# A change to a kernel

A Trainium2 kernel in raw Bass. Each change is traced through the code before it is run; then its result is given, and at the end why.

## The inputs

The reference program's inputs, by name, type and shape:

~~~text
x: float32 [4, 512, 512]
ctx_1024: float32 [4, 512, 256]
mask_BxS2_bf1: bool [4, 512]
L0_xattn_Wq: float32 [128, 256]
L0_xattn_bq: float32 [128]
L0_xattn_Wk: float32 [128, 256]
L0_xattn_bk: float32 [128]
L0_ffn_gate_w: float32 [8, 512]
L0_ffn_expert_fc1: float32 [8, 352, 512]
L0_ffn_expert_fc2: float32 [8, 352, 512]
L0_ffn_expert_proj: float32 [8, 512, 352]
L0_ffn_shared_fc1: float32 [1408, 512]
L0_ffn_shared_fc2: float32 [1408, 512]
L0_ffn_shared_proj: float32 [512, 1408]
L0_ffn_shared_gate_w: float32 [1, 512]
L1_xattn_Wq: float32 [512, 2048]
L1_xattn_Wk: float32 [256, 1024]
L1_xattn_Wv: float32 [256, 1024]
L1_xattn_Wo: float32 [2048, 512]
L1_ffn_SU_ug: float32 [512]
L1_ffn_SU_dp: float32 [2048]
L1_ffn_Wscale_ug: float32 [4096]
L1_ffn_Wscale_dp: float32 [512]
L1_ffn_W_up: float32 [2048, 512]
L1_ffn_W_gate: float32 [2048, 512]
L1_ffn_W_down: float32 [512, 2048]
~~~

## The kernel

This version passes the check below. Parts that the changes do not touch are left out, as marked.

~~~python
from contextlib import ExitStack
import numpy as np
import concourse.bass as bass
from concourse import mybir
F32 = mybir.dt.float32
F32R = mybir.dt.float32r
U8 = mybir.dt.uint8
I32 = mybir.dt.int32
ALU = mybir.AluOpType
ACT = mybir.ActivationFunctionType
AX = mybir.AxisListType
P = 128
B, S, C = 4, 512, 512
# ... lines 14 to 16 left out
TT = S // P
KC = C // P
KV = CV // P
D = 128
E, F_MOE, F_SHARED = 8, 352, 1408
RG = E + 2
# ... lines 23 to 36 left out
    def link(self, ins):
        ins.then_inc(self.sem, 1)
        self.n += 1
        self.eng.wait_ge(self.sem, self.n)
# ... lines 41 to 45 left out
def f32(ap):
    return ap.bitcast(F32)
def product(pe, out, lhs, rhs, start, stop):
    (lh, ll), (rh, rl) = lhs, rhs
    pe.matmul(out, lh, rh, start=start, stop=False)
    pe.matmul(out, lh, rl, start=False, stop=False)
    return pe.matmul(out, ll, rh, start=False, stop=stop)
def ln_buffers(sb, sem, xn):
    R = Bag()
    R.xTh, R.xTl = sb("xT_hi", [P, KC, TOK], F32R), sb("xT_lo", [P, KC, TOK], F32R)
    R.stats = sb("ln_stats", [P, NT, 6], F32)
    R.mv = sb("ln_mean_var", [P, NT, 2], F32)
    R.veps = sb("ln_var_eps", [P, NT], F32)
    R.rstd = sb("ln_rstd", [P, NT], F32)
    R.mhalf = sb("ln_minus_half", [P, TT], F32)
    R.xn = xn
    R.chain = sem("ln_chain")
    R.stats_done = sem("ln_stats_done")
    R.pool_chain = sem("ln_pool_chain")
    R.rstd_ready = sem("ln_rstd_ready")
    R.xn_ready = sem("ln_xn_ready")
    R.xn_turned = sem("ln_xn_turned")
    R.hi_ready = sem("ln_hi_ready")
    R.xT_ready = sem("ln_xT_ready")
    return R
def ln_gpsimd(pool, R, shift=None):
    ch = Chain(pool, R.pool_chain)
# ... lines 73 to 77 left out
        last = pool.tensor_tensor(R.rstd[:, t], R.veps[:, t], R.mhalf[:], ALU.pow)
# ... lines 79 to 84 left out
def ln_vector(dve, R, x, dst, bank, stored=None):
    ch = Chain(dve, R.chain)
# ... lines 87 to 100 left out
    def low(t):
        dve.wait_ge(R.hi_ready, t + 1)
        hi, lo = dst(t)
        dve.tensor_tensor(lo, bank(t)[:].rearrange("p (k n) -> p k n", k=KC), f32(hi),
                          ALU.subtract).then_inc(R.xT_ready, 1)
# ... lines 106 to 113 left out
def ln_scalar(act, R, dst, bank):
    def high(t):
        act.wait_ge(R.xn_turned, t + 1)
        act.activation(dst(t)[0], bank(t)[:].rearrange("p (k n) -> p k n", k=KC), ACT.Copy).then_inc(R.hi_ready, 1)
    return high
def program(nc, io):
# ... lines 120 to 125 left out
    with ExitStack() as top:
        x = top.enter_context(nc.sbuf_tensor("x", [P, NT, C], F32))
        ident = top.enter_context(nc.sbuf_tensor("ident", [P, P], F32))
        G = Bag()
        G.x, G.ident, G.ident_t = x, ident[:], ident
# ... lines 131 to 144 left out
def scope(nc, ctx, name):
    def sb(n, shape, dt):
        return ctx.enter_context(nc.sbuf_tensor(f"{name}_{n}", shape, dt))
    def ps(n, cols=512):
        return ctx.enter_context(nc.psum_tensor(f"{name}_{n}", [P, cols], F32))
    def sem(n):
        return ctx.enter_context(nc.semaphore(f"{name}_{n}"))
# ... lines 152 to 154 left out
def channel_attention(nc, io, G):
    WD_LAG = 2
    with ExitStack() as ctx:
        sb, ps, sem = scope(nc, ctx, "ca")
        first_sem = sem("first")
        R = ln_buffers(sb, sem, xn=[sb(f"xn{i}", [P, C], F32) for i in range(2)])
        x, ident = G.x, G.ident
# ... lines 162 to 164 left out
        Ah, Al = ([sb(f"attnT_{n}{i}", [P, TT, S], F32R) for i in range(2)] for n in ("hi", "lo"))
# ... lines 166 to 169 left out
        prob = [sb(f"prob{i}", [P, S], F32) for i in range(NPROB)]
# ... lines 171 to 188 left out
        M = Bag()
        M.ident_loaded = sem("ident_loaded")
        M.small_loaded = sem("small_loaded")
        M.const_loaded = sem("const_loaded")
        M.w_hi = sem("w_hi")
        M.w_ready = sem("w_ready")
        M.ctx_hi = sem("ctx_hi")
        M.ctx_ready = sem("ctx_ready")
        M.had_ready = sem("had_ready")
        M.qk_done = sem("qk_done")
        M.qk_hi = sem("qk_hi")
        M.qk_ready = sem("qk_ready")
        M.s_done = sem("s_done")
        M.max_ready = sem("max_ready")
        M.exp_done = sem("exp_done")
        M.norm_ready = sem("norm_ready")
        M.a_turned = sem("a_turned")
        M.a_hi = sem("a_hi")
        M.a_ready = sem("a_ready")
        M.x_done = sem("x_done")
        M.x_added = sem("x_added")
        M.chain = sem("chain")
        M.wd_scaled = sem("wd_scaled")
        M.wd_hi = sem("wd_hi")
        M.wd_ready = sem("wd_ready")
        M.wd_done = sem("wd_done")
        M.wd_out = sem("wd_out")
# ... lines 216 to 218 left out
        with nc.Block() as block:
            @block.sync
            def _(sp):
# ... lines 222 to 228 left out
                sp.dma_start(G.ident_t[:], io["ident"]).then_inc(M.ident_loaded, 16)
# ... lines 230 to 249 left out
            def _(pool):
                rstd = ln_gpsimd(pool, R)
                def ctx_low(b):
# ... lines 253 to 255 left out
                    pool.tensor_tensor(ctxl[b % 2][:], ctxr[b % 2][:], f32(ctxh[b % 2][:]),
                                       ALU.subtract).then_inc(M.ctx_ready, 1)
# ... lines 258 to 260 left out
                def wd_low(n):
# ... lines 262 to 264 left out
                    pool.tensor_tensor(wdl[n % 2][:], wds[n % 2][:], f32(wdh[n % 2][:]),
                                       ALU.subtract).then_inc(M.wd_ready, 1)
# ... lines 267 to 282 left out
            def _(act):
                high = ln_scalar(act, R, xT_tile(R), lambda t: psT)
                def ctx_high(b):
# ... lines 286 to 288 left out
                    act.activation(ctxh[b % 2][:], ctxr[b % 2][:], ACT.Copy).then_inc(M.ctx_hi, 1)
# ... lines 290 to 302 left out
                def attn_high(i):
# ... lines 304 to 307 left out
                    act.activation(Ah[b % 2][:, :, tt * P:(tt + 1) * P], columns(psA), ACT.Copy).then_inc(M.a_hi, 1)
                def wd_high(n):
# ... lines 310 to 312 left out
                    act.activation(wdh[n % 2][:], wds[n % 2][:], ACT.Copy).then_inc(M.wd_hi, 1)
                def wd_out(n):
# ... lines 315 to 317 left out
                    act.activation(wdz[n % 2][:], psW[:], ACT.Copy).then_inc(M.wd_out, 1)
                act.wait_ge(M.small_loaded, 32)
                act.activation(wh[:], wr[:], ACT.Copy).then_inc(M.w_hi, 1)
# ... lines 321 to 325 left out
                for i in range(NF + WD_LAG):
# ... lines 327 to 337 left out
                    if i == 0:
                        act.wait_ge(M.const_loaded, 32)
                        act.activation(hadr[:], had[:], ACT.Copy).then_inc(M.had_ready, 1)
# ... lines 341 to 345 left out
            def _(dve):
                ch = Chain(dve, M.chain)
                stats, norm, low = ln_vector(dve, R, x, xT_tile(R), lambda t: psT)
                def qk_low(b):
                    for j in range(2):
                        dve.wait_ge(M.qk_hi, 2 * b + j + 1)
                        dve.scalar_tensor_tensor(out=qkl[b % 2][:, j, :], in0=psQ[j][:], scalar=bias[:, j:j + 1],
                                                 in1=f32(qkh[b % 2][:, j, :]), op0=ALU.add,
                                                 op1=ALU.subtract).then_inc(M.qk_ready, 1)
                def row_max(i):
                    dve.wait_ge(M.s_done, i + 1)
                    ch.link(dve.reduce_max(mx[:, i:i + 1], psS[i % 2][:], axis=AX.X))
                    dve.tensor_scalar(nmx[:, i:i + 1], mx[:, i:i + 1], -1.0, None, ALU.mult).then_inc(M.max_ready, 1)
                def normalise(i):
                    dve.wait_ge(M.exp_done, i + 1)
                    ch.link(dve.reciprocal(inv[:, i:i + 1], tot[:, i:i + 1]))
                    dve.tensor_scalar(prob[i % NPROB][:], prob[i % NPROB][:], inv[:, i:i + 1], None,
                                      ALU.mult).then_inc(M.norm_ready, 1)
                def attn_low(i):
                    b, tt = divmod(i, TT)
                    m = slice(tt * P, (tt + 1) * P)
                    dve.wait_ge(M.a_hi, i + 1)
                    dve.tensor_tensor(Al[b % 2][:, :, m], columns(psA), f32(Ah[b % 2][:, :, m]),
                                      ALU.subtract).then_inc(M.a_ready, 1)
# ... lines 370 to 373 left out
                def add_x(t):
                    dve.wait_ge(M.x_done, t + 1)
                    dve.tensor_tensor(x[:, t, :], psX[:], x[:, t, :], ALU.add).then_inc(M.x_added, 1)
                dve.wait_ge(M.w_hi, 1)
                dve.tensor_tensor(wl[:], wr[:], f32(wh[:]), ALU.subtract).then_inc(M.w_ready, 1)
                dve.wait_ge(M.ctx_hi, 1)
                dve.tensor_tensor(ctxl[0][:], ctxr[0][:], f32(ctxh[0][:]), ALU.subtract).then_inc(M.ctx_ready, 1)
# ... lines 381 to 408 left out
            def _(pe):
                turn_x = ln_tensor(pe, R, ident, lambda t: psT)
                def qk(b):
# ... lines 412 to 414 left out
                    for j in range(2):
                        for k in range(KV):
                            last = product(pe, psQ[j][:], (wh[:, j, k, :], wl[:, j, k, :]),
                                           (ctxh[b % 2][:, k, :], ctxl[b % 2][:, k, :]), k == 0, k == KV - 1)
                        last.then_inc(M.qk_done, 1)
                def scores(i):
# ... lines 421 to 424 left out
                    m = slice(mt * P, (mt + 1) * P)
                    hi, lo = qkh[b % 2], qkl[b % 2]
                    product(pe, psS[i % 2][:], (hi[:, 0, m], lo[:, 0, m]), (hi[:, 1, :], lo[:, 1, :]),
                            True, True).then_inc(M.s_done, 1)
                def turn(i):
# ... lines 430 to 432 left out
                    for k in range(TT):
                        last = pe.transpose(psA[:, k * P:(k + 1) * P], prob[i % NPROB][:, k * P:(k + 1) * P], ident)
# ... lines 435 to 442 left out
                def weighted(t):
# ... lines 444 to 449 left out
                    tok = slice(t * P, (t + 1) * P)
                    for k in range(KC):
                        last = product(pe, psX[:], (R.xTh[:, k, tok], R.xTl[:, k, tok]),
                                       (Ah[b % 2][:, k, :], Al[b % 2][:, k, :]), k == 0, k == KC - 1)
# ... lines 454 to 474 left out
def gated_ffn(nc, io, G, name, weights, down, NG, GC, LAST):
    moe = name == "moe"
    XN = 4 if moe else 2
    STEPS = B * GC
    COUNT_STEP = 7
    LINKS = 2
    with ExitStack() as ctx:
        sb, ps, sem = scope(nc, ctx, name)
        x, ident = G.x, G.ident
        raw = [sb(f"w_raw{j}", [P, WSLICE], F32) for j in range(GC)]
        whi = [sb(f"w_hi{j}", [P, WSLICE], F32R) for j in range(GC)]
        wlo = [sb(f"w_lo{j}", [P, WSLICE], F32R) for j in range(GC)]
        act_out = [sb(f"silu{i}", [P, S], F32) for i in range(2)]
        hhi = [sb(f"hidden_hi{i}", [P, S], F32R) for i in range(2)]
        hlo = [sb(f"hidden_lo{i}", [P, S], F32R) for i in range(2)]
        psG = [ps(f"ps_gate{i}") for i in range(2)]
        psU = [ps(f"ps_up{i}") for i in range(2)]
        psY = [ps(f"ps_y{i}") for i in range(TT)]
        xn = [sb(f"xn{i}", [P, C], F32) for i in range(XN)]
        R = ln_buffers(sb, sem, xn=xn)
        PAIRS, EARLY = NT // 2, 2
        M = Bag()
        M.w_hi = sem("w_hi")
        M.w_ready = sem("w_ready")
        M.gate_done = sem("gate_done")
        M.up_done = sem("up_done")
        M.silu_done = sem("silu_done")
        M.hidden_steps = sem("hidden_steps")
        M.hidden_ready = sem("hidden_ready")
        M.hidden_free = sem("hidden_free")
        M.y_added = sem("y_added")
        M.const_loaded = sem("const_loaded")
        M.stored = sem("stored")
        M.prep = sem("prep")
        M.prep_pool = sem("prep_pool")
        M.prep_pe = sem("prep_pe")
        M.prep_act = sem("prep_act")
        M.normed = sem("normed")
        M.flown = sem("flown")
        M.rot_done = sem("rot_done")
        M.rot_hi = sem("rot_hi")
        M.rot_ready = sem("rot_ready")
        M.fold_loaded = sem("fold_loaded")
        M.fold_stored = sem("fold_stored")
        M.now_ready = sem("now_ready")
        raw_loaded = [sem(f"raw_loaded{j}") for j in range(GC)]
# ... lines 521 to 527 stand in the diff
            tiles = consts[:, E * E + E:]
            sums = sb("sums", [P, 2, P], F32)
            sums_r = sb("sums_r", [P, 2, P], F32R)
            lg = sb("logits", [P, NT, RG], F32)
# ... lines 532 to 537 left out
            first = [sb(f"is_entry{k}", [P, NT, E], F32) for k in range(2)]
# ... lines 539 to 566 left out
        else:
# ... lines 568 to 574 left out
            now = sb("scales_now", [P, 2, GC], F32)
            uTh, uTl = sb("uT_hi", [P, KC, S], F32R), sb("uT_lo", [P, KC, S], F32R)
# ... lines 577 to 580 left out
        def ln_bank(t):
            if t < 2 * EARLY:
                return psY[t]
            return (psG, psU)[t % 2][0 if t // 2 == EARLY else 1]
        rot_bank = (psG[0], psU[0])
        def pair_columns(n):
            return slice(n * 2 * P, (n + 1) * 2 * P)
# ... lines 588 to 593 left out
        def groups(eng, body):
            body(0, GC, "first")
            if NG == 3:
                body(1, GC, "middle")
            else:
                with eng.Fori(1, NG - 1) as g:
                    body(g, GC, "middle")
            body(NG - 1, LAST, "last")
        with nc.Block() as block:
            @block.sync
            def _(sp):
                if moe:
                    sp.dma_start(gr[:], io["router"]).then_inc(M.const_loaded, 16)
# ... lines 607 to 612 left out
                def load_chunk(g, j):
                    if down is None:
                        sp.dma_start(raw[j][:], weights[g * GC + j]).then_inc(raw_loaded[j], 16)
                    else:
                        sp.dma_start(raw[j][:, 0:2 * C], weights[g * GC + j]).then_inc(raw_loaded[j], 16)
                        sp.dma_start(raw[j][:, 2 * C:], down[g * GC + j]).then_inc(raw_loaded[j], 16)
                for j in range(GC):
# ... lines 620 to 626 left out
                def refill(g, gc):
                    for j in range(gc):
                        sp.wait_ge(M.w_ready, ((g - 1) * GC + j + 1) * 3)
                        load_chunk(g, j)
                if NG == 3:
                    refill(1, GC)
                else:
                    with sp.Fori(1, NG - 1) as g:
                        refill(g, GC)
# ... lines 636 to 647 left out
            def _(pool):
# ... lines 649 to 651 left out
                if moe:
                    ch = Chain(pool, M.prep_pool)
                    had_v, fold_v = (d.rearrange("n p c -> p n c") for d in (G.had_dram, G.fold_dram))
                    for k in range(C // FOLD):
                        c = slice(k * FOLD, (k + 1) * FOLD)
# ... lines 657 to 660 left out
                        for st in range(4):
                            src = fold[st % 2][:].rearrange("p (a two b) c -> p a two (b c)", two=2, b=1 << st)
                            dst = fold[1 - st % 2][:].rearrange("p (a two b) c -> p a two (b c)", two=2, b=1 << st)
                            pool.tensor_tensor(dst[:, :, 0, :], src[:, :, 0, :], src[:, :, 1, :], ALU.add).then_inc(M.prep_pool, 1)
                            ch.n += 1
                            ch.link(pool.tensor_tensor(dst[:, :, 1, :], src[:, :, 0, :], src[:, :, 1, :], ALU.subtract))
                        pool.dma_start(fold_v[:, :, c], fold[0][:]).then_inc(M.fold_stored, 16)
                    pool.wait_ge(M.fold_stored, 16 * (C // FOLD))
                    ch.link(pool.memset(slots[:], 0))
# ... lines 670 to 688 left out
            def _(act):
                def split_hi(g, j):
                    act.wait_ge(raw_loaded[j], 16 * raw_parts * (g + 1))
                    for part in range(3):
                        c = slice(part * C, (part + 1) * C)
                        act.activation(whi[j][:, c], raw[j][:, c], ACT.Copy).then_inc(M.w_hi, 1)
                high = ln_scalar(act, R, ln_dst, ln_bank)
                def rot_high(n):
                    for half in range(2):
                        act.wait_ge(M.rot_done, 2 * n + half + 1)
                        act.activation(R.xTh[:, 2 * half:2 * half + 2, pair_columns(n)],
                                       rot_bank[half][:].rearrange("p (m n) -> p m n", m=2), ACT.Copy).then_inc(M.rot_hi, 1)
                def high_pair(n):
                    if not moe and n >= 2:
                        act.wait_ge(M.rot_done, 2 * (n - 1))
                    high(2 * n)
# ... lines 705 to 711 stand in the diff
                def norm_pair(n):
                    for t in (2 * n, 2 * n + 1):
                        if t % TT == 0:
                            act.wait_ge(R.rstd_ready, t // TT + 1)
# ... lines 716 to 728 left out
                    rot_high(1)
                split_hi(0, 1)
                if not moe:
# ... lines 732 to 740 stand in the diff
                        high_pair(turned_at(s))
                    if rotated_at(s) is not None:
                        rot_high(rotated_at(s))
# ... lines 744 to 749 stand in the diff
                        b, j = divmod(s, gc)
                        if s < gc - (GC - 2):
                            act.wait_ge(M.hidden_free, g * STEPS + s + 1)
                            split_hi(g, GC - 2 + s)
                        if b == B - 1 and j >= 2 and which != "last":
                            act.wait_ge(M.hidden_free, g * STEPS + s + 1)
                            split_hi(g + 1, j - 2)
                        act.wait_ge(M.gate_done, g * STEPS + s + 1)
                        act.wait_ge(M.hidden_ready, g * STEPS + s + 1)
                        if not moe and s == 0:
                            act.wait_ge(M.now_ready, g + 1)
                        ins = act.activation(act_out[s % 2][:], psG[s % 2][:], ACT.Silu, scale=1.0 if moe else now[:, 1, j:j + 1])
                        ins.then_inc(M.silu_done, 1)
# ... lines 763 to 769 stand in the diff
            def _(dve):
                def split_lo(g, j):
                    for part in range(3):
                        c = slice(part * C, (part + 1) * C)
                        dve.wait_ge(M.w_hi, (g * GC + j) * 3 + part + 1)
                        last = dve.tensor_tensor(wlo[j][:, c], raw[j][:, c], f32(whi[j][:, c]), ALU.subtract)
# ... lines 776 to 781 left out
                def scale_and_fly(t):
# ... lines 783 to 785 left out
                    def butterfly(dst, src, view):
                        src, dst = (v[:].rearrange(view, two=2, n=P) for v in (src, dst))
                        dve.tensor_tensor(dst[:, :, 0, :], src[:, :, 0, :], src[:, :, 1, :], ALU.add).then_inc(M.flown, 1)
                        fly.n += 1
                        return dve.tensor_tensor(dst[:, :, 1, :], src[:, :, 0, :], src[:, :, 1, :], ALU.subtract)
# ... lines 791 to 793 left out
                def rot_low(n):
                    for half in range(2):
                        dve.wait_ge(M.rot_hi, 2 * n + half + 1)
                        rows = (slice(None), slice(2 * half, 2 * half + 2), pair_columns(n))
                        dve.tensor_tensor(R.xTl[rows], rot_bank[half][:].rearrange("p (m n) -> p m n", m=2),
                                          f32(R.xTh[rows]), ALU.subtract).then_inc(M.rot_ready, 1)
                for t in range(TT):
                    stats(t)
# ... lines 802 to 812 stand in the diff
                        t = slice(4 * q, 4 * q + 4)
                        own = pr[:, t, :].unsqueeze(3).broadcast_to([P, 4, E, E])
                        other = pr[:, t, :].unsqueeze(2).broadcast_to([P, 4, E, E])
                        rt.link(dve.tensor_tensor(beats[:], other, own, ALU.is_gt))
                        rt.link(dve.tensor_tensor(ties[:], other, own, ALU.is_equal))
                        rt.link(dve.tensor_tensor(ties[:], ties[:], lower.unsqueeze(1).broadcast_to([P, 4, E, E]), ALU.mult))
                        rt.link(dve.tensor_tensor(beats[:], beats[:], ties[:], ALU.add))
                        rt.link(dve.reduce_sum(rank[:, t, :], beats[:], axis=AX.X))
                    def choose():
                        for k in range(2):
                            rt.link(dve.tensor_scalar(first[k][:], rank[:], float(k), None, ALU.is_equal))
                            rt.link(dve.tensor_tensor(scr[:], pr[:], first[k][:], ALU.mult))
                            rt.link(dve.reduce_sum(weight[k][:], scr[:], axis=AX.X))
                        dve.tensor_tensor(chosen[:], first[0][:], first[1][:], ALU.add).then_inc(M.routed, 1)
                    def count():
                        dve.wait_ge(M.counted, 1)
                        dve.tensor_copy(slot[:], psG[1][:, 0:NT * E].rearrange("p (t e) -> p t e", t=NT)).then_inc(M.routed, 1)
                        dve.tensor_copy(load[:], psU[1][:, 0:E]).then_inc(M.routed, 1)
                        dve.wait_ge(M.routed, 3)
                    def place_tiles():
# ... lines 833 to 837 left out
                        rt.link(dve.tensor_tensor(end[:], start[:], ntile[:], ALU.add))
# ... lines 839 to 843 left out
                        rt.link(dve.tensor_tensor(slot[:], slot[:], start[:].unsqueeze(1).broadcast_to([P, NT, E]), ALU.add))
                    def place_entries(k):
                        rt.link(dve.tensor_tensor(scr[:], slot[:], first[k][:], ALU.mult))
                        rt.link(dve.reduce_sum(posf[k][:], scr[:], axis=AX.X))
                        rt.link(dve.tensor_copy(pos[k][:], posf[k][:]))
                        rt.link(dve.tensor_scalar(low7[:], pos[k][:], P - 1, None, ALU.bitwise_and))
                        rt.link(dve.tensor_scalar(high[:], pos[k][:], P.bit_length() - 1, None, ALU.logical_shift_right))
                        rt.link(dve.tensor_copy(entries[k][:].bitcast(F32)[:, :, 1], weight[k][:]))
                        rt.link(dve.tensor_scalar(posf[k][:], low7[:], float(TILES * SUBS), None, ALU.mult))
# ... lines 853 to 859 stand in the diff
                            rank_experts(s - 2)
                        if s == 6:
                            choose()
                        if s == COUNT_STEP:
# ... lines 864 to 867 left out
                else:
                    dve.wait_ge(M.const_loaded, 48)
                    up_s, gate_s = scales[:, 0, :], scales[:, 1, :]
                    ch.link(dve.tensor_tensor(up_s, tabs[:, 0, :], tabs[:, 2, :], ALU.mult))
                    ch.link(dve.tensor_scalar(up_s, up_s, float((C * INTER) ** -0.5), None, ALU.mult))
                    ch.link(dve.tensor_scalar(gate_s, tabs[:, 1, :], float(C ** -0.5), None, ALU.mult))
                    dve.tensor_copy(now[:], scales[:, :, 0:GC]).then_inc(M.now_ready, 1)
# ... lines 875 to 901 left out
                def body(g, gc, which):
                    def add_x(b):
                        dve.wait_ge(M.hidden_free, g * STEPS + (b + 1) * gc + 2)
                        for lt in range(TT):
# ... lines 906 to 912 stand in the diff
                                ins = dve.tensor_tensor(x[:, t, :], psY[lt][:], x[:, t, :], ALU.add)
                            ins.then_inc(M.y_added, 1)
                    for s in range(B * gc):
                        b, j = divmod(s, gc)
                        if s < gc - (GC - 2):
                            split_lo(g, GC - 2 + s)
# ... lines 919 to 925 left out
                        if moe:
                            ins = dve.tensor_tensor(hid[:], psU[s % 2][:], act_out[s % 2][:], ALU.mult)
                        else:
                            ins = dve.scalar_tensor_tensor(out=hid[:], in0=psU[s % 2][:], scalar=now[:, 0, j:j + 1],
# ... lines 930 to 935 left out
                        dve.tensor_tensor(hlo[s % 2][:], hid[:], f32(hhi[s % 2][:]), ALU.subtract).then_inc(M.hidden_ready, 1)
                        if j == 0 and b >= 1:
                            add_x(b - 1)
                        if which == "first":
# ... lines 940 to 942 left out
                    if not moe and which != "last":
                        dve.tensor_copy(now[:], scales[:, :, bass.ds((g + 1) * GC, GC)]).then_inc(M.now_ready, 1)
# ... lines 945 to 947 left out
            def _(pe):
                turn_x = ln_tensor(pe, R, ident, ln_bank)
                def rotate(n):
                    pe.wait_ge(R.xT_ready, 2 * n + 2)
                    pe.wait_ge(M.prep_act, 1)
                    if n >= 1:
                        pe.wait_ge(M.rot_ready, 2 * n)
                    c = slice(n % 2 * 2 * P, (n % 2 + 1) * 2 * P)
                    for k in range(KC):
                        rows = rot_bank[k // 2][:, k % 2 * 2 * P:(k % 2 + 1) * 2 * P]
                        pe.matmul(rows, hadr[:], uTh[:, k, c], start=True, stop=False)
                        last = pe.matmul(rows, hadr[:], uTl[:, k, c], start=False, stop=True)
                        if k % 2:
# ... lines 961 to 971 stand in the diff
                        pe.wait_ge(M.routed, 1)
                        pe.wait_ge(M.hidden_steps, (at + 2) * LINKS + 1)
                        for d in range(NT):
                            pe.matmul(psG[1][:, d * E:NT * E], sums_r[:, min(d, 1), :],
                                      chosen[:, 0:NT - d, :].rearrange("p t e -> p (t e)"), start=d == 0, stop=d == NT - 1)
                        for t in range(NT):
                            last = pe.matmul(psU[1][:, 0:E], sums_r[:, 1, :], chosen[:, t, :], start=t == 0, stop=t == NT - 1)
# ... lines 979 to 985 left out
                def gate_up(g, gc, s, which):
                    b, j = divmod(s % (B * gc), gc)
                    at = g * STEPS + s
                    if which == "first":
                        if j == 0 and s < STEPS:
                            pe.wait_ge(R.xT_ready if moe else M.rot_ready, TT * (b + 1))
                        if s >= 2:
                            if turned_at(s - 2) is not None:
                                pe.wait_ge(R.xT_ready, 2 * turned_at(s - 2) + 2)
# ... lines 995 to 1001 stand in the diff
                        for k in range(KC):
                            c = slice(o + k * P, o + (k + 1) * P)
                            tok = slice(b * S, (b + 1) * S)
# ... lines 1005 to 1011 stand in the diff
                    if j == 0:
                        pe.wait_ge(M.y_added, (g * B + b) * TT + 1)
                    for lt in range(TT):
# ... lines 1015 to 1020 stand in the diff
                    if turned_at(s) is not None:
                        turn_x(2 * turned_at(s))
                        turn_x(2 * turned_at(s) + 1)
                    if rotated_at(s) is not None and s > 0:
                        rotate(rotated_at(s))
                    if moe and s % GC == 2:
                        logits(s // GC)
                def body(g, gc, which):
                    for s in range(B * gc):
                        if moe and which == "middle" and s == COUNT_STEP + 1:
                            pe.wait_ge(M.routed, 3)
                        if not (which == "last" and s == B * gc - 1):
                            gate_up(g, gc, s + 1, which)
                        if which == "first":
# ... lines 1035 to 1041 stand in the diff
                groups(pe, body)
def sparse_experts(nc, io, G):
    GATE, UP, DOWN = 0, KC * F_MOE, 2 * KC * F_MOE
    widths = [min(P, F_MOE - f * P) for f in range(FCH)]
    with ExitStack() as ctx:
        sb, ps, sem = scope(nc, ctx, "ex")
        ident = G.ident
# ... lines 1049 to 1052 left out
        xh = [sb(f"xT_hi{i}", [P, KC, SLOTS], F32R) for i in range(2)]
        xl = [sb(f"xT_lo{i}", [P, KC, SLOTS], F32R) for i in range(2)]
# ... lines 1055 to 1059 left out
        mask8 = sb("mask", [P, B * S], U8)
# ... lines 1061 to 1063 left out
        M = Bag()
# ... lines 1065 to 1069 left out
        M.weight_now = sem("weight_now")
        M.mask_loaded = sem("mask_loaded")
        M.gu_hi = sem("gate_up_hi")
        M.gu_ready = sem("gate_up_ready")
        M.down_hi = sem("down_hi")
        M.down_ready = sem("down_ready")
        M.turned = sem("turned")
        M.x_hi = sem("x_hi")
        M.x_ready = sem("x_ready")
        M.h_done = sem("h_done")
        M.silu_done = sem("silu_done")
        M.prod_done = sem("prod_done")
        M.hidden_hi = sem("hidden_hi")
        M.hidden_ready = sem("hidden_ready")
        M.y_done = sem("y_done")
        M.y_copied = sem("y_copied")
        def steps(eng, body):
            body(0, 0, "first")
# ... lines 1088 to 1094 left out
        with nc.Block() as block:
# ... lines 1096 to 1114 left out
            def _(pool):
                def add_rows(j):
                    for u in range(SUBS):
# ... lines 1118 to 1121 left out
                        pool.indirect_dma_start(
                            out=G.x_dram, out_offset=bass.IndirectOffsetOnAxis(ap=G.slot_token[:, n:n + 1], axis=0),
                            in_=ysb[u][:], in_offset=None, compute_op=ALU.add).then_inc(y_summed[u], 16)
# ... lines 1125 to 1139 left out
            def _(act):
                def split_gate_up(j, p):
                    act.wait_ge(gu_loaded[p], (j + 2 - p) * 8)
                    for a, b in ((GATE, UP), (UP, DOWN)):
                        act.activation(whi[p][:, a:b], raw[p][:, a:b], ACT.Copy).then_inc(M.gu_hi, 1)
                def split_down(j, p):
                    act.wait_ge(down_loaded[p], (j + 2 - p) * 8)
                    act.activation(whi[p][:, DOWN:], raw[p][:, DOWN:], ACT.Copy).then_inc(M.down_hi, 1)
                def turned_high(j, p):
                    for u in range(SUBS):
                        act.wait_ge(M.turned, SUBS * j + u + 1)
                        act.activation(xh[p][:, :, u * P:(u + 1) * P], psT[u][:].rearrange("p (k n) -> p k n", k=KC),
                                       ACT.Copy).then_inc(M.x_hi, 1)
                def weigh_y(j, p):
                    act.wait_ge(M.weight_now, j + 1)
                    for u in range(SUBS):
# ... lines 1156 to 1158 left out
                        act.activation(ysb[u][:], psY[u][:], ACT.Copy, scale=wnow[p][:, u:u + 1]).then_inc(M.y_copied, 1)
# ... lines 1160 to 1163 left out
                def body(j, p, which):
# ... lines 1165 to 1168 left out
                    for f, w in enumerate(widths):
                        act.wait_ge(M.h_done, FCH * j + f + 1)
                        if which != "first":
# ... lines 1172 to 1175 left out
                    if which != "first":
# ... lines 1177 to 1182 left out
            def _(dve):
                def split_gate_up(j, p):
                    for n, (a, b) in enumerate(((GATE, UP), (UP, DOWN))):
                        dve.wait_ge(M.gu_hi, 2 * j + n + 1)
                        dve.tensor_tensor(wlo[p][:, a:b], raw[p][:, a:b], f32(whi[p][:, a:b]), ALU.subtract).then_inc(M.gu_ready, 1)
                def split_down(j, p):
                    dve.wait_ge(M.down_hi, j + 1)
                    dve.tensor_tensor(wlo[p][:, DOWN:], raw[p][:, DOWN:], f32(whi[p][:, DOWN:]), ALU.subtract).then_inc(M.down_ready, 1)
                def turned_low(j, p):
                    for u in range(SUBS):
                        dve.wait_ge(M.x_hi, SUBS * j + u + 1)
                        dve.tensor_tensor(xl[p][:, :, u * P:(u + 1) * P], psT[u][:].rearrange("p (k n) -> p k n", k=KC),
                                          f32(xh[p][:, :, u * P:(u + 1) * P]), ALU.subtract).then_inc(M.x_ready, 1)
# ... lines 1196 to 1198 left out
                def body(j, p, which):
# ... lines 1200 to 1204 left out
                    for f, w in enumerate(widths):
                        dve.wait_ge(M.silu_done, FCH * j + f + 1)
                        if which != "first":
# ... lines 1208 to 1211 left out
                    for f, w in enumerate(widths):
                        dve.wait_ge(M.prod_done, FCH * j + f + 1)
                        if which != "first":
# ... lines 1215 to 1217 left out
                        dve.tensor_tensor(hl[f][0:w, :], prod[f][0:w, :], f32(hh[f][0:w, :]), ALU.subtract).then_inc(M.hidden_ready, 1)
# ... lines 1219 to 1222 left out
                dve.tensor_scalar(G.mask_bias[:], mask8[:], MASKED, -MASKED, ALU.mult, ALU.add)
                dve.reduce_max(G.any_key[:], mask8[:].rearrange("p (b s) -> p b s", b=B), axis=AX.X)
            @block.tensor
            def _(pe):
                def turn(j, p):
# ... lines 1228 to 1230 left out
                    for u in range(SUBS):
                        for k in range(KC):
                            last = pe.transpose(psT[u][:, k * P:(k + 1) * P], rows[p][u][:, k * P:(k + 1) * P], ident)
                        last.then_inc(M.turned, 1)
                def down(j, p):
# ... lines 1236 to 1238 left out
                    for u in range(SUBS):
                        m = slice(u * P, (u + 1) * P)
                        for f, w in enumerate(widths):
                            c = slice(DOWN + f * C, DOWN + (f + 1) * C)
                            ins = product(pe, psY[u][:], (hh[f][0:w, m], hl[f][0:w, m]),
# ... lines 1244 to 1246 left out
                def body(j, p, which):
                    pe.wait_ge(M.gu_ready, 2 * (j + 1))
                    pe.wait_ge(M.x_ready, SUBS * (j + 1))
                    if which != "first":
                        pe.wait_ge(M.prod_done, FCH * j)
                    for f, w in enumerate(widths):
                        for o, half in ((GATE, 0), (UP, SLOTS)):
                            for k in range(KC):
                                c = slice(o + k * F_MOE + f * P, o + k * F_MOE + f * P + w)
                                ins = product(pe, psH[f][0:w, half:half + SLOTS], (whi[p][:, c], wlo[p][:, c]),
                                              (xh[p][:, k, :], xl[p][:, k, :]), k == 0, k == KC - 1)
# ... lines 1258 to 1260 left out
                    if which != "first":
# ... lines 1262 to 1264 left out
def cross_attention(nc, io, G):
# ... lines 1266 to 1271 left out
    with ExitStack() as ctx:
        sb, ps, sem = scope(nc, ctx, "xa")
        x, ident = G.x, G.ident
        ctxr = [sb(f"ctx{i}", [P, KV, S], F32) for i in range(2)]
        ctxh, ctxl = sb("ctx_hi", [P, KV, S], F32R), sb("ctx_lo", [P, KV, S], F32R)
        NQ, NKV, NO = KC * HPG * D, 2 * KV * D, HPG * C
# ... lines 1278 to 1282 left out
        qh, ql = ([sb(f"q_{n}{i}", [P, S], F32R) for i in range(2)] for n in ("hi", "lo"))
        kh, kl = ([sb(f"k_{n}{i}", [P, S], F32R) for i in range(2)] for n in ("hi", "lo"))
        vh, vl = sb("v_hi", [P, S], F32R), sb("v_lo", [P, S], F32R)
        o_hi = [sb(f"out_hi{i}", [P, S], F32R) for i in range(3)]
        o_lo = [sb(f"out_lo{i}", [P, S], F32R) for i in range(3)]
        prob = [sb(f"prob{i}", [P, S], F32) for i in range(4)]
        PTh, PTl = sb("probT_hi", [P, TT, S], F32R), sb("probT_lo", [P, TT, S], F32R)
# ... lines 1290 to 1297 left out
        R = ln_buffers(sb, sem, xn=prob[2:])
        x_loaded = [sem(f"x_loaded{b}") for b in range(B)]
        vT = sb("vT", [P, S], F32)
        shift = sb("ln_shift", [P, NT], F32)
        M = Bag()
        ctx_loaded = [sem(f"ctx_loaded{i}") for i in range(2)]
        M.qkv_loaded = sem("qkv_loaded")
        M.o_loaded = sem("o_loaded")
        M.qk_hi = sem("qk_hi")
        M.qk_ready = sem("qk_ready")
        M.wv_hi = sem("wv_hi")
        M.wv_ready = sem("wv_ready")
        M.wo_hi = sem("wo_hi")
        M.wo_ready = sem("wo_ready")
        M.ctx_hi = sem("ctx_hi")
        M.ctx_ready = sem("ctx_ready")
        M.proj_done = sem("proj_done")
        M.proj_hi = sem("proj_hi")
        M.proj_ready = sem("proj_ready")
        M.s_done = sem("s_done")
        M.max_ready = sem("max_ready")
        M.exp_done = sem("exp_done")
        M.norm_ready = sem("norm_ready")
        M.p_turned = sem("p_turned")
        M.pt_hi = sem("pt_hi")
        M.pt_ready = sem("pt_ready")
        M.o_done = sem("o_done")
        M.x_added = sem("x_added")
        M.chain = sem("chain")
        M.v_turned = sem("v_turned")
        M.v_hi = sem("v_hi")
        M.v_ready = sem("v_ready")
# ... lines 1330 to 1347 left out
        def groups(eng, body):
            body(0, "first")
# ... lines 1350 to 1356 left out
        with nc.Block() as block:
            @block.sync
            def _(sp):
                def load_x(b):
                    rows = G.x_dram[b * S:(b + 1) * S, :].rearrange("(t p) c -> p t c", p=P)
# ... lines 1362 to 1386 left out
            def _(pool):
                rstd = ln_gpsimd(pool, R, shift)
                def ctx_low(pair, b):
                    pool.wait_ge(M.ctx_hi, pair + 1)
                    pool.tensor_tensor(ctxl[:], ctxr[b % 2][:], f32(ctxh[:]), ALU.subtract).then_inc(M.ctx_ready, 1)
# ... lines 1392 to 1400 left out
            def _(act):
                def split_qk(g):
                    act.wait_ge(M.qkv_loaded, 16 * (g + 1))
                    act.activation(qkvh[:, 0:NQK], rqkv[:, 0:NQK], ACT.Copy).then_inc(M.qk_hi, 1)
                def split_v(g):
                    act.activation(qkvh[:, NQK:], rqkv[:, NQK:], ACT.Copy).then_inc(M.wv_hi, 1)
                def split_o(g):
                    act.wait_ge(M.o_loaded, 16 * (g + 1))
                    act.activation(woh[:], ro, ACT.Copy).then_inc(M.wo_hi, 1)
                def proj_high(at, out):
                    act.wait_ge(M.proj_done, at.n + 1)
                    act.activation(out[:], psP[at.bank][:], ACT.Copy).then_inc(M.proj_hi, 1)
# ... lines 1413 to 1416 left out
                def turned_high(i, tt):
                    act.wait_ge(M.p_turned, i + 1)
                    act.activation(PTh[:, :, tt * P:(tt + 1) * P], psT[tt % 2][:].rearrange("p (k n) -> p k n", k=TT),
                                   ACT.Copy).then_inc(M.pt_hi, 1)
                act.wait_ge(ctx_loaded[0], 16)
                act.activation(ctxh[:], ctxr[0][:], ACT.Copy).then_inc(M.ctx_hi, 1)
# ... lines 1423 to 1441 left out
                def body(g, which):
                    for ul, b, h, pair, u, i, left in units(g, which):
# ... lines 1444 to 1456 left out
                        if h == 0:
                            proj_high(this_v(pair), vT)
                            if left >= 2:
                                act.wait_ge(ctx_loaded[(b + 1) % 2], 16 * (g * (B // 2) + (b + 1) // 2 + 1))
                                act.activation(ctxh[:], ctxr[(b + 1) % 2][:], ACT.Copy).then_inc(M.ctx_hi, 1)
# ... lines 1462 to 1464 left out
                        if h == 0:
                            act.wait_ge(M.v_turned, pair + 1)
                            act.activation(vh[:], psO[1][:], ACT.Copy).then_inc(M.v_hi, 1)
# ... lines 1468 to 1483 left out
            def _(dve):
                def split_qk(g):
                    dve.wait_ge(M.qk_hi, g + 1)
                    dve.tensor_tensor(qkvl[:, 0:NQK], rqkv[:, 0:NQK], f32(qkvh[:, 0:NQK]), ALU.subtract).then_inc(M.qk_ready, 1)
                def split_v(g):
                    dve.wait_ge(M.wv_hi, g + 1)
                    dve.tensor_tensor(qkvl[:, NQK:], rqkv[:, NQK:], f32(qkvh[:, NQK:]), ALU.subtract).then_inc(M.wv_ready, 1)
                def split_o(g):
                    dve.wait_ge(M.wo_hi, g + 1)
                    dve.tensor_tensor(wol[:], ro, f32(woh[:]), ALU.subtract).then_inc(M.wo_ready, 1)
                def proj_low(at, hi, lo):
                    dve.wait_ge(M.proj_hi, at.n + 1)
                    dve.tensor_tensor(lo[:], psP[at.bank][:], f32(hi[:]), ALU.subtract).then_inc(M.proj_ready, 1)
# ... lines 1497 to 1512 left out
                def turned_low(i, tt):
                    dve.wait_ge(M.pt_hi, i + 1)
                    dve.tensor_tensor(PTl[:, :, tt * P:(tt + 1) * P], psT[tt % 2][:].rearrange("p (k n) -> p k n", k=TT),
                                      f32(PTh[:, :, tt * P:(tt + 1) * P]), ALU.subtract).then_inc(M.pt_ready, 1)
                def add_x(pair, b, tt):
                    dve.wait_ge(M.o_done, pair * TT + tt + 1)
                    t = TT * b + tt
                    dve.tensor_tensor(x[:, t, :], psO[tt % 2][:], x[:, t, :], ALU.add).then_inc(M.x_added, 1)
# ... lines 1521 to 1542 left out
                def body(g, which):
                    for ul, b, h, pair, u, i, left in units(g, which):
# ... lines 1545 to 1569 left out
                        if h == 0:
                            dve.wait_ge(M.v_hi, pair + 1)
                            dve.tensor_tensor(vl[:], psO[1][:], f32(vh[:]), ALU.subtract).then_inc(M.v_ready, 1)
# ... lines 1573 to 1593 left out
            def _(pe):
# ... lines 1595 to 1602 left out
                def query(at, b, h, ks):
                    for k in ks:
                        tok = slice(b * S, (b + 1) * S)
# ... lines 1606 to 1623 left out
                def scores(i, tt, q, k):
                    at_least(pe, M.max_ready, i - 1)
                    m = slice(tt * P, (tt + 1) * P)
                    product(pe, psS[tt % 2][:], (qh[q][:, m], ql[q][:, m]), (kh[k][:], kl[k][:]), True, True).then_inc(M.s_done, 1)
# ... lines 1628 to 1778 left out
~~~

## The check

Each version is built for the chip and then run in the instruction-level simulator with its race detector on. The run must end, and the outputs must be finite and agree with the reference within bounds. A version can fail by a data race, a semaphore race, a deadlock, NaN or inf, wrong values, a read of memory that it has not written, or a refusal by the build. The simulator fills memory that was never written with NaN and refuses most reads of bytes that still belong to an earlier tile.

## Change 1, to the kernel above

~~~diff
--- before.py
+++ after.py
@@ -521,7 +521,10 @@
         raw_parts = 1 if down is None else 2
         if moe:
             gr = sb("router", [P, KC, RG], F32)
-            grh, grl = sb("router_hi", [P, KC, RG], F32R), sb("router_lo", [P, KC, RG], F32R)
+            grs = sb("router_hi_lo", [P, KC, 2 * RG], F32R)
+            grh, grl = grs[:, :, 0:RG], grs[:, :, RG:]
+            lgT = sb("logitsT", [2 * RG, S], F32)
+            fold2 = sb("sum_of_parts", [2 * RG, RG], F32)
             consts = sb("route_consts", [P, E * E + E + TILES], F32)
             lower = consts[:, 0:E * E].rearrange("p (a b) -> p a b", a=E)
             fills = consts[:, E * E:E * E + E]
@@ -705,7 +708,7 @@
                     high(2 * n + 1)
                 act.wait_ge(M.const_loaded, 48)
                 if moe:
-                    act.activation(grh[:], gr[:], ACT.Copy).then_inc(M.prep_act, 1)
+                    act.activation(grh, gr[:], ACT.Copy).then_inc(M.prep_act, 1)
                     act.activation(sums_r[:], sums[:], ACT.Copy).then_inc(M.prep_act, 1)
                 else:
                     act.activation(hadr[:], had[:], ACT.Copy).then_inc(M.prep_act, 1)
@@ -732,9 +735,9 @@
                     norm_pair(2)
                 def gates(b):
                     t = slice(TT * b, TT * b + TT)
-                    act.wait_ge(M.prep_pe, b + 1)
-                    act.activation(lg[:, t, :], psG[0][:, 0:TT * RG].rearrange("p (t e) -> p t e", t=TT), ACT.Copy).then_inc(M.prep_act, 1)
-                    act.wait_ge(M.prep_act, 3 + 2 * b)
+                    act.wait_ge(M.prep_pe, 2 * b + 2)
+                    act.activation(lg[:, t, :], psU[0][:, 0:TT * RG].rearrange("p (t e) -> p t e", t=TT), ACT.Copy).then_inc(M.prep_act, 1)
+                    act.wait_ge(M.prep_act, 4 + 3 * b)
                     act.activation(sig[:, t], lg[:, t, E], ACT.Sigmoid).then_inc(M.prep_act, 1)
                 def beside(s):
                     if turned_at(s) is not None:
@@ -744,6 +747,9 @@
                     if not moe and turned_at(s + 1) is not None:
                         norm_pair(turned_at(s + 1))
                     if moe and s % GC == 2:
+                        act.wait_ge(M.prep_pe, 2 * (s // GC) + 1)
+                        act.activation(lgT[:], psG[0][0:2 * RG, :], ACT.Copy).then_inc(M.prep_act, 1)
+                    if moe and s % GC == 3:
                         gates(s // GC)
                 def body(g, gc, which):
                     for s in range(B * gc):
@@ -763,7 +769,7 @@
                         if which == "first":
                             beside(s)
                         if moe and which == "middle" and s == 1:
-                            act.wait_ge(M.prep, 3)
+                            act.wait_ge(M.prep, 4)
                             act.activation(pr[:], pr[:], ACT.Exp).then_inc(M.prep_act, 1)
                 groups(act, body)
             @block.vector
@@ -802,11 +808,12 @@
                 ch = Chain(dve, M.prep)
                 if moe:
                     dve.wait_ge(M.prep_act, 1)
-                    ch.link(dve.tensor_tensor(grl[:], gr[:], f32(grh[:]), ALU.subtract))
+                    ch.link(dve.tensor_tensor(grl, gr[:], f32(grh), ALU.subtract))
+                    ch.link(dve.tensor_tensor(fold2[:], ident[0:2 * RG, 0:RG], ident[0:2 * RG, RG:2 * RG], ALU.add))
                     rt = Chain(dve, M.route_chain)
                     def rank_experts(q):
                         if q == 0:
-                            dve.wait_ge(M.prep_act, 3 + 2 * B)
+                            dve.wait_ge(M.prep_act, 3 + 3 * B)
                             rt.link(dve.reduce_sum(sc1[:], pr[:], axis=AX.X))
                             rt.link(dve.reciprocal(sc1[:], sc1[:]))
                             rt.link(dve.tensor_tensor(pr[:], pr[:], sc1[:].unsqueeze(2).broadcast_to([P, NT, E]), ALU.mult))
@@ -853,7 +860,7 @@
                         dve.tensor_tensor(place[k][:], posf[k][:], high[:], ALU.add).then_inc(M.places_ready, 1)
                     def route(s):
                         if s == 0:
-                            dve.wait_ge(M.prep_act, 2 + 2 * B)
+                            dve.wait_ge(M.prep_act, 2 + 3 * B)
                             ch.link(dve.reduce_max(sc1[:], lg[:, :, 0:E], axis=AX.X))
                             ch.link(dve.tensor_tensor(pr[:], lg[:, :, 0:E], sc1[:].unsqueeze(2).broadcast_to([P, NT, E]), ALU.subtract))
                         if 2 <= s < 6:
@@ -906,7 +913,7 @@
                             t = TT * b + lt
                             if moe:
                                 if lt == 0:
-                                    dve.wait_ge(M.prep_act, 4 + 2 * b)
+                                    dve.wait_ge(M.prep_act, 5 + 3 * b)
                                 ins = dve.scalar_tensor_tensor(out=x[:, t, :], in0=psY[lt][:], scalar=sig[:, t:t + 1],
                                                                in1=x[:, t, :], op0=ALU.mult, op1=ALU.add)
                             else:
@@ -961,11 +968,16 @@
                             last.then_inc(M.rot_done, 1)
                 def logits(b):
                     pe.wait_ge(M.prep, 1)
+                    tok = slice(b * S, (b + 1) * S)
+                    for k in range(KC):
+                        pe.matmul(psG[0][0:2 * RG, :], grs[:, k, :], R.xTh[:, k, tok], start=k == 0, stop=False)
+                        last = pe.matmul(psG[0][0:2 * RG, :], grs[:, k, :], R.xTl[:, k, tok], start=False, stop=k == KC - 1)
+                    last.then_inc(M.prep_pe, 1)
+                def turn_logits(b):
+                    pe.wait_ge(M.prep, 2)
+                    pe.wait_ge(M.prep_act, 3 + 3 * b)
                     for t in range(TT):
-                        for k in range(KC):
-                            tok = slice((TT * b + t) * P, (TT * b + t + 1) * P)
-                            last = product(pe, psG[0][:, t * RG:(t + 1) * RG], (R.xTh[:, k, tok], R.xTl[:, k, tok]),
-                                           (grh[:, k, :], grl[:, k, :]), k == 0, k == KC - 1)
+                        last = pe.matmul(psU[0][:, t * RG:(t + 1) * RG], lgT[:, t * P:(t + 1) * P], fold2[:], start=True, stop=True)
                     last.then_inc(M.prep_pe, 1)
                 if moe:
                     def count_entries(at):
@@ -995,7 +1007,7 @@
                             if rotated_at(s - 2) is not None:
                                 pe.wait_ge(M.rot_ready, 2 * rotated_at(s - 2) + 2)
                             if moe and (s - 2) % GC == 2:
-                                pe.wait_ge(M.prep_act, 3 + 2 * ((s - 2) // GC))
+                                pe.wait_ge(M.prep_act, 4 + 3 * ((s - 2) // GC))
                     pe.wait_ge(M.w_ready, (g * GC + s // (B * gc) * gc + j + 1) * 3)
                     pe.wait_ge(M.hidden_steps, at * LINKS + 1)
                     for bank, o, done in ((psG, 0, M.gate_done), (psU, C, M.up_done)):
@@ -1005,7 +1017,7 @@
                             last = product(pe, bank[s % 2][:], (whi[j][:, c], wlo[j][:, c]),
                                            (R.xTh[:, k, tok], R.xTl[:, k, tok]), k == 0, k == KC - 1)
                         last.then_inc(done, 1)
-                def down_step(g, gc, s):
+                def down_step(g, gc, s, which):
                     b, j = divmod(s, gc)
                     at = g * STEPS + s
                     pe.wait_ge(M.hidden_ready, at + 3)
@@ -1015,6 +1027,8 @@
                         m = slice(lt * P, (lt + 1) * P)
                         last = product(pe, psY[lt][:], (hhi[s % 2][:, m], hlo[s % 2][:, m]),
                                        (whi[j][:, 2 * C:], wlo[j][:, 2 * C:]), j == 0, j == gc - 1)
+                        if moe and which == "first" and s % GC == 2 and lt == TT // 2 - 1:
+                            turn_logits(s // GC)
                     last.then_inc(M.hidden_free, 1)
                 def beside(s):
                     pe.wait_ge(M.hidden_steps, (s + 2) * LINKS + 1)
@@ -1035,7 +1049,7 @@
                             beside(s)
                         if moe and which == "middle" and s == COUNT_STEP:
                             count_entries(g * STEPS + s)
-                        down_step(g, gc, s)
+                        down_step(g, gc, s, which)
                         if which == "first" and s == 0 and not moe:
                             rotate(rotated_at(s))
                 gate_up(0, GC, 0, "first")
~~~

### Trace

1. The hunks in order.
   - Setup: `grs` [P, KC, 20] F32R replaces the two router halves, and `grh`, `grl` become views of it. New `lgT` [20, 512] and `fold2` [20, 10], both F32.
   - Scalar prep: writes the `grh` view.
   - `gates(b)`: waits `prep_pe` 2b+2, reads `psU[0]` instead of `psG[0]`, self-waits `prep_act` 4+3b.
   - Scalar `beside`: at `s % GC == 2` it copies `psG[0][0:20, :]` to `lgT`; `gates` moves to `s % GC == 3`.
   - Scalar Exp: waits `prep` 4.
   - Vector prep: `grl`, then a new link for `fold2`; `rank_experts`, `route` and `add_x` get new `prep_act` counts.
   - Tensor: `logits` writes `psG[0][0:20, :]`; new `turn_logits` writes `psU[0]`.
   - `gate_up`: waits `prep_act` 4+3((s-2)//GC). `down_step` takes `which` and calls `turn_logits` after lt = 1; its call is updated.

2. Constants. F_SHARED = 1408 is 11 chunks of 128. With `NG == 3` and the `gc - (GC - 2)` split logic, GC = 4 and LAST = 3, so STEPS = 16. The `s % GC == 2` steps are 2, 6, 10, 14; the `== 3` steps are 3, 7, 11, 15.

3. Arithmetic of the new matmuls. Stationary `grs[:, k, :]` is [128, 20], moving `R.xTh[:, k, tok]` is [128, 512], and the output is [20, 512] fp32, exactly one 2 KiB bank. Rows 0–9 hold the high router part and rows 10–19 the low part. `fold2[i, j]` is ident[i, j] + ident[i, 10+j], which is 1 at i = j and at i = j+10. `lgT[:, t*P:(t+1)*P]` transposed times `fold2` gives [128, 10], the sum of both parts. The values are right. Each `turn_logits` matmul has `start=True`; the Trainium skill's PSUM page says this clears bits over the bank, not data, and no group there continues, so the four column ranges stand.

4. Who writes the new operands first? `grh` is prep_act 1; `grl` is prep 1, and `logits` has `pe.wait_ge(M.prep, 1)`. `fold2` is prep 2, and `turn_logits` has `pe.wait_ge(M.prep, 2)`. `lgT(b)` is prep_act 3+3b, which `turn_logits` awaits. The rewrite of `lgT` for b+1 follows `prep_pe` 2b+3, later than the turn of b at 2b+2. These close.

5. Counts on `prep_act`: 2 from prep, then lgT 3+3b, lg 4+3b, sig 5+3b; the total after four batches is 14 = 2+3B, and Exp makes 15 = 3+3B. The waits in `route`, `rank_experts` and `add_x` (5+3b) match. `prep` is grl 1, fold2 2, reduce_max 3, subtract 4, so Exp's wait of 4 matches. No count is off by one.

6. Banks. PE `beside(s)` waits `hidden_steps` (s+2)*2+1, while `gate_up(s)` waits 2s+1 to reuse banks s%2 last read at step s-2. So `beside(2)` starts once the product of step 2 has read `psU[0]`, after silu read `psG[0]`. `logits(0)` and `turn_logits(0)` therefore write free banks. The next writer is `gate_up(4)`, which waits `prep_act` 4, the lg copy. No bank race. That last wait needs an order check, since the increment it awaits has moved to a later scalar step.

7. Tensor queue around step 3, from `body`: step 2 is `gate_up(3)`, `beside(2)` with `logits(0)`, `down_step(2)` with `turn_logits(0)`. Step 3 is `gate_up(4)` first, then `beside(3)`, then `down_step(3)`. In `gate_up(4)`, (4-2) % 4 == 2, so the queue stops at `pe.wait_ge(M.prep_act, 4)` before anything of `beside(3)`.

8. Scalar queue around step 3. Silu(2), then `beside(2)`: wait `prep_pe` 1, copy `lgT`, prep_act = 3. Silu(3), then `beside(3)`: first `if turned_at(s) is not None: high_pair(turned_at(s))`, then the rotation and norm lines, and only then `gates(0)`, whose first activation gives prep_act = 4. `high(t)` begins with `act.wait_ge(R.xn_turned, t + 1)`. If turned_at(3) is a pair, that wait is met by `turn_x` in PE `beside(3)`, which stands behind `gate_up(4)`.

9. Is turned_at(3) a pair? The definition is left out, but printed lines constrain it.
   - `ln_bank` puts pairs 0 and 1 in psY, pair 2 in bank index 0, and pairs 3 to 7 in `psG[1]`, `psU[1]`.
   - In `beside(s)` the banks of parity 1-s%2 have just been filled by `gate_up(s+1)`, so pairs from 3 on need odd s. The `gate_up` wait on `turned_at(s - 2)` agrees with that parity.
   - `gate_up(8)`, in step 7 before `beside(7)`, waits `xT_ready` TT*(b+1) = 12, which needs pairs up to 5 turned at s ≤ 6. The odd steps available are 1, 3, 5, one pair each, for pairs 3, 4, 5.
   - So turned_at(3) = 4 if pair 3 is turned inside the loop. Only an unseen turn of pair 3 ahead of the loop would leave a slot free. Pairs 6 and 7 similarly must precede `gate_up(12)` in step 11, which puts them at odd steps such as 7 and 9.

10. Following it: the scalar queue waits `xn_turned` 9 (tile 8). The tensor queue waits `prep_act` 4. The turn of tile 8 sits behind the tensor wait, and the lg copy sits behind the scalar wait. No other instruction that can still run increments either count. Vector step 4 needs silu(4), which also stands behind the blocked scalar queue. This is a closed cycle.

11. Did the earlier order have it? There `gates(0)` ran in scalar `beside(2)`, an even step past 0 where no bank-1 pair can turn, and gave the lg copy before `beside(3)`. `gate_up(4)` then waited only on work of step 2 or earlier. Moving `gates` to the odd step, behind `high_pair`, while keeping its wait ahead of `beside(3)` creates the cycle.

12. Remaining places. Vector `add_x(0)` at step 4 waits prep_act 5, downstream of the same stop. Space growth is lgT 2048 bytes plus fold2 40 per partition, small. The `fold2` inputs both start at partition 0. Nothing fails earlier.

13. Weighing: values, counts, operands and bank ordering close. The cycle between `high(8)` on the scalar engine and `gate_up(4)` on the tensor engine does not depend on timing, and rests on one unseen definition that bank parity and deadlines nearly fix. The forecast is a deadlock in step 3 of the first group of the shared experts.

Verdict before the run: it deadlocks (chance of passing: 8 in 100).

### Result

The version deadlocked.

~~~text
DeadlockException: Deadlock detected!
simulate(): machine quiescent with 22 timeline(s) still parked — deadlock:
  core 0 I-1493: parked on SemWait { wait: SyncWait { sync_type: semaphore, id: 149, ant_name: Some("moe_ln_xn_ready"), wait_mode: sem_ge_imm, wait_value: Some(11), wait_reg: None }, receive_overhead_ns: 0 }
  core 0 I-1574: parked on SemWait { wait: SyncWait { sync_type: semaphore, id: 146, ant_name: Some("moe_ln_stats_done"), wait_mode: sem_ge_imm, wait_value: Some(16), wait_reg: None }, receive_overhead_ns: 35 }
  core 0 I-1997: parked on SemWait { wait: SyncWait { sync_type: semaphore, id: 150, ant_name: Some("moe_ln_xn_turned"), wait_mode: sem_ge_imm, wait_value: Some(9), wait_reg: None }, receive_overhead_ns: 8 }
  core 0 I-2338: parked on SemWait { wait: SyncWait { sync_type: semaphore, id: 151, ant_name: Some("moe_ln_hi_ready"), wait_mode: sem_ge_imm, wait_value: Some(9), wait_reg: None }, receive_overhead_ns: 7 }
[cut]
~~~

## Trying a fix

Step 10 names the cycle. In the message, I-1997 parked on `moe_ln_xn_turned` at 9 is its scalar half, `high(8)`, and I-2338 on `moe_ln_hi_ready` at 9 is vector fallout. The printed part shows no `prep_act` line. `gates` must precede `high_pair`.

~~~diff
--- before.py
+++ after.py
@@ -741,4 +741,6 @@
                     act.activation(sig[:, t], lg[:, t, E], ACT.Sigmoid).then_inc(M.prep_act, 1)
                 def beside(s):
+                    if moe and s % GC == 3:
+                        gates(s // GC)
                     if turned_at(s) is not None:
                         high_pair(turned_at(s))
@@ -750,6 +752,4 @@
                         act.wait_ge(M.prep_pe, 2 * (s // GC) + 1)
                         act.activation(lgT[:], psG[0][0:2 * RG, :], ACT.Copy).then_inc(M.prep_act, 1)
-                    if moe and s % GC == 3:
-                        gates(s // GC)
                 def body(g, gc, which):
                     for s in range(B * gc):
~~~

`gates(0)` now needs only `prep_pe` 2 from `down_step(2)`, which stands ahead of `gate_up(4)` on the tensor queue. The copy then raises `prep_act` to 4 before `high(8)` waits. Steps 7, 11 and 15 follow the same order. Every count and the space total stay as they were. The remaining risk is a fault in the new logits path or in left-out lines that the early stop hid. Chance of passing: 88 in 100.

The patched version passed the check.

The run confirms that calling `gates` ahead of `high_pair` cures the deadlock, and the new logits path passes with it; the patched version was not run on a chip. "`gates` must precede `high_pair`" holds only while the tensor queue keeps its order: turning the tiles of steps 3 and 7 before `gate_up(4)` and `gate_up(8)`, once `hidden_steps` shows their banks free, is another place, untested.

## Why change 1 failed

Two in-order queues deadlock when each is stopped at a wait and the only instruction that can meet it stands behind the wait at which the other queue is stopped. The rule comes from the code's queue order and semaphores. Before the change the `lg` copy, called in an earlier scalar `beside`, was ahead of `high_pair` of step 3. A chip would hang too, since the Trainium skill's debugging page names unsatisfiable waits as a cause of hangs (not run).

The trace in hindsight. Steps 7, 8 and 10 decided it. Step 9 rested on the left-out `turned_at` and argued that step 3 turns pair 4; the message's `xn_turned` at 9, with `hi_ready` at 9, settles that doubt, since tile 8 opens pair 4. GC = 4 and LAST = 3 in step 2 also lean on left-out lines and fit the result.

Step 5's totals hold on a recount: 2 + 3·4 = 14, and Exp makes 15. The pass of the patched version agrees with steps 3 to 6, which closed the values, the counts and the banks.

To carry over. When a copy that frees a bank is moved to a later step of one in-order queue, check every wait now ahead of it against the other queue: the instruction meeting that wait must not stand behind the wait for the copy.
